# A change to a kernel

A Trainium2 kernel in Tile for eight cores. Each change is traced through the code before it is run; then its result is given, and at the end why.

## The inputs

From the reference program:

~~~python
kernel_name = 'mk_macaron_d1_jaxref_r8_b2c473'
_drawn_inputs = setup_float32
def setup_float32(seed: int=0):
    np.random.seed(seed)
    _w = jnp.asarray
    def _L0_attn_setup():
        import jax, jax.numpy as jnp
        import numpy as np
        HIDDEN = 512
        HEAD_DIM = 128
        N_Q_HEADS = 32
        N_KV_HEADS = 8
        SLIDING_WINDOW = 128
        ROPE_THETA = 10000.0
        BATCH, SEQ = (1, 256)
        def _rope(t, pos):
            d = t.shape[-1]
            half = d // 2
            inv_freq = ROPE_THETA ** (-jnp.arange(half, dtype=jnp.float32) / half)
            ang = pos[:, None].astype(jnp.float32) * inv_freq[None, :]
            cos = jnp.cos(ang)[None, :, None, :]
            sin = jnp.sin(ang)[None, :, None, :]
            t1, t2 = (t[..., :half], t[..., half:])
            return jnp.concatenate([t1 * cos - t2 * sin, t1 * sin + t2 * cos], axis=-1)
        key = jax.random.key(0)
        ks = jax.random.split(key, 5)
        w_scale = HIDDEN ** (-0.5)
        return {'x': jax.random.normal(ks[0], (BATCH, SEQ, HIDDEN), jnp.float32), 'wq': jax.random.normal(ks[1], (HIDDEN, N_Q_HEADS * HEAD_DIM), jnp.float32) * w_scale, 'wk': jax.random.normal(ks[2], (HIDDEN, N_KV_HEADS * HEAD_DIM), jnp.float32) * w_scale, 'wv': jax.random.normal(ks[3], (HIDDEN, N_KV_HEADS * HEAD_DIM), jnp.float32) * w_scale, 'wo': jax.random.normal(ks[4], (N_Q_HEADS * HEAD_DIM, HIDDEN), jnp.float32) * w_scale}
    _L0_attn_in = _L0_attn_setup()
    def _L0_ffn_setup():
        import jax, jax.numpy as jnp
        import numpy as np
        B, S, D, O, E, R = (2, 512, 512, 512, 8, 16)
        TOP_K = 2
        SCALING = 32.0 / 16.0
        key = jax.random.key(0)
        k = jax.random.split(key, 6)
        x = jax.random.normal(k[0], (B, S, D), dtype=jnp.float32)
        W_base = jax.random.normal(k[1], (O, D), dtype=jnp.float32) * 0.02
        b_base = jax.random.normal(k[2], (O,), dtype=jnp.float32) * 0.02
        W_router = jax.random.normal(k[3], (E, D), dtype=jnp.float32) * 0.01
        lora_A = jax.random.normal(k[4], (E, R, D), dtype=jnp.float32) * (1.0 / np.sqrt(D))
        lora_B = jax.random.normal(k[5], (E, O, R), dtype=jnp.float32) * 0.02
        return {'x': x, 'W_base': W_base, 'b_base': b_base, 'W_router': W_router, 'lora_A': lora_A, 'lora_B': lora_B}
    _L0_ffn_in = _L0_ffn_setup()
    _d = {'L0_attn_x': _L0_attn_in['x'], 'L0_attn_wq': _L0_attn_in['wq'], 'L0_attn_wk': _L0_attn_in['wk'], 'L0_attn_wv': _L0_attn_in['wv'], 'L0_attn_wo': _L0_attn_in['wo'], 'L0_ffn_W_base': _L0_ffn_in['W_base'], 'L0_ffn_b_base': _L0_ffn_in['b_base'], 'L0_ffn_W_router': _L0_ffn_in['W_router'], 'L0_ffn_lora_A': _L0_ffn_in['lora_A'], 'L0_ffn_lora_B': _L0_ffn_in['lora_B']}
    _x0 = _d['L0_attn_x']
    _d['L0_attn_x'] = jax.random.normal(jax.random.fold_in(jax.random.key(0), 1), (4, 256, 512), dtype=_x0.dtype)
    del _x0
    return _d
def setup_float32(seed=0):
    import zlib
    import numpy as np
    out = dict(_drawn_inputs(seed))
    spreads = {}
    factors = {}
    for name, (base, spread) in spreads.items():
        noise = np.random.default_rng([zlib.crc32(name.encode()), seed]).standard_normal(out[name].shape)
        drawn = base * np.exp(spread * noise) if base else spread * noise
        out[name] = jnp.asarray(drawn.astype(out[name].dtype))
    for name, factor in factors.items():
        out[name] = (out[name] * factor).astype(out[name].dtype)
    return out
def setup_inputs():
    return {k: jnp.asarray(v).astype(jnp.bfloat16) for k, v in setup_float32(0).items()}
~~~

## The kernel

This version passes the check below.

~~~python
import numpy as np
from concourse import bass, mybir
from concourse.masks import make_identity
from concourse.libnrt import (
    PhysicalAddress,
    get_dma_mask_from_physical,
    logical_to_physical_core_id,
)
F32 = mybir.dt.float32
BF16 = mybir.dt.bfloat16
U32 = mybir.dt.uint32
U16 = mybir.dt.uint16
ALU = mybir.AluOpType
ACTF = mybir.ActivationFunctionType
AX = mybir.AxisListType
POOL = mybir.EngineType.Pool
D = 512
NH = 16
NG = 4
EPS = 1e-5
NEG = -1.0e30
def input_shard_spec():
    b = ("core_a", "core_b")
    return {
        "L0_attn_x": (b, None, None),
        "L0_attn_wq": (None, "hbm"),
        "L0_attn_wk": (None, "hbm"),
        "L0_attn_wv": (None, "hbm"),
        "L0_attn_wo": ("hbm", None),
    }
def _bf16(a):
    import ml_dtypes
    return np.ascontiguousarray(a).astype(ml_dtypes.bfloat16)
def _tables():
    half = 64
    inv = 10000.0 ** (-np.arange(half, dtype=np.float64) / half)
    ang = np.arange(256, dtype=np.float64)[None, :] * inv[:, None]
    cos = np.concatenate([np.cos(ang), np.cos(ang)], 0)
    sin = np.concatenate([np.sin(ang), -np.sin(ang)], 0)
    sm = 128 ** -0.5
    i = np.arange(128)
    low = i[None, :] <= i[:, None]
    rope = np.concatenate([cos, sin, cos * sm, sin * sm], 1)
    masks = np.concatenate([np.ones((128, 128)), low.T.astype(np.float64), np.where(low, 0.0, NEG)], 1)
    return _bf16(np.concatenate([rope, masks], 1)), (~low).astype(np.uint16)
def _phys(arm, rank):
    base = arm.logical - arm.logical % 8
    return logical_to_physical_core_id(base + rank, arm.node_id_4, trn_type="TRN2")
def _route(arm, src, dst):
    ps, pd = _phys(arm, src), _phys(arm, dst)
    return PhysicalAddress.from_phys(pd), get_dma_mask_from_physical(ps, pd)
def kernel(tc, ins, outs):
    from contextlib import ExitStack
    nc = tc.nc
    x_d = ins["L0_attn_x"]
    wq_d, wk_d, wv_d, wo_d = (ins["L0_attn_" + n] for n in ("wq", "wk", "wv", "wo"))
    wb_d, bb_d, wr_d = ins["L0_ffn_W_base"], ins["L0_ffn_b_base"], ins["L0_ffn_W_router"]
    la_d, lb_d = ins["L0_ffn_lora_A"], ins["L0_ffn_lora_B"]
    out = outs[0]
    tabs, mask_u = _tables()
    tab_t = nc.inline_tensor(tabs, name="rope_and_masks")
    msk_t = nc.inline_tensor(mask_u, name="prev_mask")
    with ExitStack() as st:
        sb = st.enter_context(tc.sbuf_pool(name="sb", bufs=1))
        wk_ = st.enter_context(tc.sbuf_pool(name="work", bufs=2))
        ps = st.enter_context(tc.psum_pool(name="ps", bufs=1))
        def work(shape, dt, tag, bufs=None):
            kw = {} if bufs is None else {"bufs": bufs}
            return wk_.tile(shape, dt, tag=tag, name=tag, **kw)
        def psum(shape, tag, dt=F32):
            return ps.tile(shape, dt, tag=tag, name=tag, bufs={"q": 2, "s": 3, "t": 1, "o": 1, "y": 1}[tag])
        fin = [sb.tile([128, 3, n], BF16, name=f"fin{i}") for i, n in enumerate((D, D // 2, D // 2))]
        rcv = [sb.tile([128, D], BF16, name=f"rcv{t}") for t in range(2)]
        idn = sb.tile([128, 128], BF16, name="idn")
        hot = sb.tile([128, 256], BF16, name="hot")
        nc.vector.memset(hot[:], 0.5)
        make_identity(nc, idn[:])
        for f in fin:
            nc.vector.memset(f[:], 0.0)
        cc = st.enter_context(
            tc.collective(
                replica_groups=[list(range(8))],
                shared_outs=[fin[0][:], fin[1][:], fin[2][:], rcv[0][:], rcv[1][:]],
                sems=5,
            )
        )
        x_sb = sb.tile([128, 2, D], BF16, name="x_sb")
        wb_sb = sb.tile([128, 4, D], BF16, name="wb_sb")
        la_sb = sb.tile([128, D], BF16, name="la_sb")
        wr_sb = sb.tile([8, D], BF16, name="wr_sb")
        bb_bc = sb.tile([128, D], BF16, name="bb_bc")
        lb_sb = sb.tile([128, 4, 8, 16], BF16, name="lb_sb")
        ctab = sb.tile([128, 4 * 256 + 3 * 128], BF16, name="ctab")
        msk = sb.tile([128, 128], U16, name="msk")
        wk_sb = sb.tile([128, 4, D], BF16, name="wk_sb")
        wv_sb = sb.tile([128, 4, D], BF16, name="wv_sb")
        wq_sb = sb.tile([128, 4, 2048], BF16, name="wq_sb")
        wo_sb = sb.tile([128, NH, D], BF16, name="wo_sb")
        def load_wq(q):
            nc.sync.dma_start(
                out=wq_sb[:, :, q * 512 : (q + 1) * 512],
                in_=wq_d[:, q * 512 : (q + 1) * 512].rearrange("(k p) n -> p k n", p=128),
            )
        def load_wo(q):
            nc.sync.dma_start(
                out=wo_sb[:, q * 4 : (q + 1) * 4, :],
                in_=wo_d[q * 512 : (q + 1) * 512, :].rearrange("(h p) n -> p h n", p=128),
            )
        nc.sync.dma_start(out=x_sb[:, 0, :], in_=x_d[0, 0:128, :])
        nc.sync.dma_start(out=la_sb[:], in_=la_d[:, :, :].rearrange("e r d -> (e r) d"))
        nc.sync.dma_start(out=wb_sb[:], in_=wb_d[:, :].rearrange("(c p) d -> p c d", p=128))
        nc.sync.dma_start(out=bb_bc[:], in_=bb_d[:].rearrange("(a o) -> a o", a=1).to_broadcast([128, D]))
        nc.sync.dma_start(out=x_sb[:, 1, :], in_=x_d[0, 128:256, :])
        for c in range(4):
            nc.sync.dma_start(out=lb_sb[:, c], in_=lb_d[:, c * 128 : (c + 1) * 128, :].rearrange("e p r -> p e r"))
        nc.sync.dma_start(out=wk_sb[:], in_=wk_d[:, :].rearrange("(k p) n -> p k n", p=128))
        nc.sync.dma_start(out=ctab[:], in_=tab_t[:, :])
        load_wq(0)
        nc.sync.dma_start(out=wv_sb[:], in_=wv_d[:, :].rearrange("(k p) n -> p k n", p=128))
        load_wq(1)
        load_wq(2)
        load_wo(0)
        nc.sync.dma_start(out=msk[:], in_=msk_t[:, :])
        load_wq(3)
        load_wo(1)
        load_wo(2)
        load_wo(3)
        def bcast(a, n):
            return a.rearrange("p (o s) -> p o s", o=1).to_broadcast([128, n, a.shape[-1]])
        def rope_tab(j, t):
            return ctab[:, j * 256 + t * 128 : j * 256 + (t + 1) * 128]
        ONELOW, ADDM = ctab[:, 1024:1280], ctab[:, 1280:1408]
        IDN = idn[:]
        nc.gpsimd.dma_start(out=wr_sb[:], in_=wr_d[:, :])
        nc.scalar.preload_act_table_set("natural_log_exp_and_others")
        iota = sb.tile([128, 8], F32, name="iota")
        nc.gpsimd.iota(iota[:], [[1, 8]], base=0, channel_multiplier=0, allow_small_or_imprecise_dtypes=True)
        cb = sb.tile([128, 2], F32, name="cb")
        nc.vector.memset(cb[:, 0:1], EPS)
        nc.vector.memset(cb[:, 1:2], 1.0)
        wbT = sb.tile([128, 4, D], BF16, name="wbT")
        aT = sb.tile([128, 4, 136], BF16, name="aT")
        bT = sb.tile([128, D], BF16, name="bT")
        bh = sb.tile([128, D], F32, name="bh")
        def keep_warm(n, cols=256, bank="y"):
            pt = psum([128, 512], bank)
            for _ in range(n):
                nc.tensor.matmul(pt[:, 0:cols], hot[:, 0:128], hot[:, 0:cols], start=True, stop=True)
        def stats(src, tag):
            mv = moments(src, tag)
            return mv, rstd(mv, tag)
        def moments(src, tag):
            s6 = work([128, 6], F32, "s6" + tag)
            mv = work([128, 2], F32, "mv" + tag)
            nc.vector.bn_stats(s6[:], src)
            nc.vector.bn_aggr(mv[:], s6[:])
            return mv
        def rstd(mv, tag):
            rs = work([128, 1], F32, "rs" + tag)
            nc.scalar.activation(rs[:], mv[:, 1:2], ACTF.Ln, bias=cb[:, 0:1])
            nc.scalar.activation(rs[:], rs[:], ACTF.Exp, scale=-0.5)
            return rs
        def transpose_z(z, dst, banks, first=0):
            n = 4 // len(banks)
            for b, tag in enumerate(banks):
                pt = psum([128, n, 128], tag, BF16)
                for k in range(n):
                    c = (b * n + k) * 128
                    nc.tensor.transpose(pt[:, k, :], z[:, c : c + 128], IDN)
                (nc.vector.tensor_copy if b != first else nc.scalar.copy)(dst[:, b * n : (b + 1) * n], pt[:])
        class Ffn:
            def __init__(self, xin, xbias, xout, tag, banks):
                self.xin, self.xbias, self.xout, self.tag = xin, xbias, xout, tag
                self.bz, self.bh, self.bt, self.bb = banks
            def stat(self):
                self.moments()
                self.rstd()
            def moments(self):
                self.mv = moments(self.xin, self.tag)
            def rstd(self):
                self.rs = rstd(self.mv, self.tag)
            def center(self):
                self.z = work([128, D], BF16, "z", bufs=3)
                nc.vector.tensor_scalar(self.z[:], self.xin, self.mv[:, 0:1], None, ALU.subtract)
            def norm(self, first=0):
                self.zT = work([128, 4, 128], BF16, "zT")
                transpose_z(self.z, self.zT[:], self.bz, first)
            def route(self):
                self.ph = ph = psum([128, 136], self.bh)
                for k in range(4):
                    nc.tensor.matmul(ph[:], self.zT[:, k, :], aT[:, k, :], start=k == 0, stop=k == 3)
            def top2(self):
                ph = self.ph
                lg = work([128, 8], F32, "lg")
                mx = work([128, 8], F32, "mx")
                mi = work([128, 8], U32, "mi")
                mf = work([128, 2], F32, "mf")
                dl = work([128, 1], F32, "dl")
                w1 = work([128, 1], F32, "w1")
                e2 = work([128, 8], F32, "e2")
                df = work([128, 8], F32, "df")
                we = work([128, 8], F32, "we")
                nc.vector.tensor_copy(lg[:], ph[:, 128:136])
                nc.vector.max(mx[:], lg[:])
                nc.vector.tensor_sub(dl[:], mx[:, 1:2], mx[:, 0:1])
                self.r = lg, mx, mi, mf, w1, e2, df, we
                self.dl = dl
            def soft(self):
                w1 = self.r[4]
                nc.scalar.activation(w1[:], self.dl[:], ACTF.Exp, scale=self.rs[:])
                nc.scalar.activation(w1[:], w1[:], ACTF.Ln, bias=cb[:, 1:2])
                nc.scalar.activation(w1[:], w1[:], ACTF.Exp, scale=-1.0)
            def gate(self, between=None):
                lg, mx, mi, mf, w1, e2, df, we = self.r
                nc.vector.max_index(mi[:], mx[:], lg[:])
                if between:
                    between()
                nc.vector.tensor_copy(mf[:], mi[:, 0:2])
                nc.vector.tensor_scalar(e2[:], iota[:], mf[:, 1:2], None, ALU.is_equal)
                nc.vector.scalar_tensor_tensor(df[:], iota[:], mf[:, 0:1], e2[:], ALU.is_equal, ALU.subtract)
            def gate_pool(self):
                lg, mx, mi, mf, w1, e2, df, we = self.r
                e1 = work([128, 8], F32, "e1")
                nc.vector.max_index(mi[:], mx[:], lg[:])
                nc.gpsimd.tensor_copy(mf[:], mi[:, 0:2])
                nc.gpsimd.tensor_scalar(e2[:], iota[:], mf[:, 1:2], None, ALU.is_equal)
                nc.gpsimd.tensor_scalar(e1[:], iota[:], mf[:, 0:1], None, ALU.is_equal)
                nc.gpsimd.tensor_sub(df[:], e1[:], e2[:])
                nc.gpsimd.tensor_scalar(df[:], df[:], w1[:], None, ALU.mult)
                nc.gpsimd.tensor_add(we[:], df[:], e2[:])
            def weigh(self):
                lg, mx, mi, mf, w1, e2, df, we = self.r
                nc.vector.scalar_tensor_tensor(we[:], df[:], w1[:], e2[:], ALU.mult, ALU.add)
                self.scale_lora()
            def scale_lora(self):
                ph, we = self.ph, self.r[-1]
                self.hw = hw = work([128, 8, 16], BF16, "hw")
                nc.vector.tensor_mul(
                    hw[:],
                    ph[:, 0:128].rearrange("p (e r) -> p e r", e=8),
                    we[:].rearrange("p (e o) -> p e o", o=1).to_broadcast([128, 8, 16]),
                )
            def base(self, ks=range(4)):
                if 0 in ks:
                    self.pb = psum([128, D], self.bb)
                for k in ks:
                    nc.tensor.matmul(self.pb[:], self.zT[:, k, :], wbT[:, k, :], start=k == 0, stop=False)
            def lora(self):
                self.lora_turn()
                self.lora_copy()
            def lora_turn(self):
                self.pt = psum([128, 128], self.bt, BF16)
                nc.tensor.transpose(self.pt[:], self.hw[:].rearrange("p e r -> p (e r)"), IDN)
            def lora_copy(self):
                self.hT = work([128, 128], BF16, "hT")
                nc.scalar.copy(self.hT[:], self.pt[:])
            def base_half(self, i):
                pb = psum([128, 256], "q")
                for k in range(4):
                    nc.tensor.matmul(pb[:], self.zT[:, k, :], wbT[:, k, i * 256 : i * 256 + 256], start=k == 0, stop=False)
                return pb
            def finish_half(self, i, pb):
                cols = slice(i * 256, i * 256 + 256)
                nc.tensor.matmul(pb[:], self.hT[:], bT[:, cols], start=False, stop=True)
                nc.vector.scalar_tensor_tensor(x3h[i][:], pb[:], self.rs[:], self.xbias[:, cols], ALU.mult, ALU.add)
            def finish(self):
                nc.tensor.matmul(self.pb[:], self.hT[:], bT[:], start=False, stop=True)
                nc.vector.scalar_tensor_tensor(self.xout, self.pb[:], self.rs[:], self.xbias, ALU.mult, ALU.add)
        x1 = [sb.tile([128, D], F32, name=f"x1_{t}") for t in range(2)]
        x2 = [sb.tile([128, D], F32, name=f"x2_{t}") for t in range(2)]
        x3 = [sb.tile([128, D], BF16, name="x3_0"), None]
        xb = [sb.tile([128, D], F32, name=f"xb_{t}") for t in range(2)]
        xc = [sb.tile([128, D], F32, name=f"xc_{t}") for t in range(2)]
        z2T = [sb.tile([128, 4, 128], BF16, name=f"z2T_{t}") for t in range(2)]
        kr = [sb.tile([128, NG, 128], BF16, name=f"kr_{t}") for t in range(2)]
        v0 = sb.tile([128, D], BF16, name="v0")
        dv = sb.tile([128, D], BF16, name="dv")
        n2 = {}
        mv2 = {}
        def stat2(t):
            mv2[t] = moments(x1[t][:], "n")
        def rstd2(t):
            n2[t] = mv2[t], rstd(mv2[t], "n")
        z2 = {}
        def center2(t):
            mv, rs = n2[t]
            z2[t] = work([128, D], BF16, "z", bufs=3)
            nc.vector.tensor_scalar(z2[t][:], x1[t][:], mv[:, 0:1], rs[:], ALU.subtract, ALU.mult)
        def norm2(t, banks):
            transpose_z(z2[t], z2T[t][:], banks)
        class Rope:
            def __init__(self, t, dst, tab):
                self.cos, self.sin = bcast(rope_tab(tab, t), 4), bcast(rope_tab(tab + 1, t), 4)
                self.dst = dst
            def evac(self, pq):
                self.qb = work([128, 4, 128], BF16, "qb", bufs=3)
                nc.scalar.copy(self.qb[:], pq[:])
            def low(self, eng):
                self.rb = work([128, 4, 128], BF16, "rb", bufs=4)
                eng.tensor_mul(self.rb[0:64], self.qb[64:128], self.sin[64:128])
            def high(self, eng):
                eng.tensor_mul(self.rb[64:128], self.qb[0:64], self.sin[0:64])
            def cosine(self):
                self.ra = work([128, 4, 128], BF16, "ra", bufs=4)
                nc.vector.tensor_mul(self.ra[:], self.qb[:], self.cos)
            def add(self):
                nc.vector.tensor_add(self.dst, self.ra[:], self.rb[:])
        def project(pq, w, c0, t, heads):
            for hh in heads:
                c = c0 + hh * 128
                for k in range(4):
                    nc.tensor.matmul(pq[:, hh, :], w[:, k, c : c + 128], z2T[t][:, k, :], start=k == 0, stop=k == 3)
        rk = [Rope(t, kr[t][:], 2) for t in range(2)]
        def K(t, bank):
            pk = psum([128, 4, 128], bank)
            project(pk, wk_sb, 0, t, range(4))
            rk[t].evac(pk)
        def V(t, bank):
            pv = psum([128, D], bank)
            for k in range(4):
                nc.tensor.matmul(pv[:], z2T[t][:, k, :], wv_sb[:, k, :], start=k == 0, stop=k == 3)
            if t == 0:
                nc.scalar.copy(v0[:], pv[:])
            else:
                nc.vector.tensor_sub(dv[:], pv[:], v0[:])
        qr, pq, rq, pn, pT, oT, sc, nm, pe, ls = {}, {}, {}, {}, {}, {}, {}, {}, {}, {}
        def Q(u, half):
            t, g = divmod(u, 4)
            if half == 0:
                pq[u] = psum([128, 4, 128], "q")
            project(pq[u], wq_sb, g * 512, t, range(half * 2, half * 2 + 2))
            if half == 1:
                qr[u] = work([128, 4, 128], BF16, "qr", bufs=4)
                rq[u] = Rope(t, qr[u][:], 0)
                rq[u].evac(pq[u])
        def S(j):
            t, pr = divmod(j, 8)
            g = pr // 2
            u = j // 2
            q = qr[u]
            hs = (pr % 2) * 2
            if t == 0:
                s = psum([128, 2, 128], "s")
                nc.tensor.matmul(s[:], IDN, bcast(ADDM, 2), start=True, stop=False, skip_group_check=True)
                for hh in range(2):
                    nc.tensor.matmul(s[:, hh, :], q[:, hs + hh, :], kr[0][:, g, :], start=False, stop=True, skip_group_check=True)
                sc[j] = s[:]
            else:
                s = psum([128, 2, 256], "s")
                for hh in range(2):
                    for b in range(2):
                        nc.tensor.matmul(s[:, hh, b * 128 : (b + 1) * 128], q[:, hs + hh, :], kr[b][:, g, :], start=True, stop=True)
                sc[j] = s[:, :, 128:256]
                sc[j, 0] = s[:, :, 0:128]
        def M0(j):
            if j >= 8:
                nc.vector.copy_predicated(sc[j], bcast(msk[:], 2), sc[j, 0])
        def M1(j):
            nm[j] = work([128, 2], F32, "nm", bufs=4)
            nc.vector.tensor_reduce(nm[j][:], sc[j], AX.X, ALU.max, negate=True)
        def E(j):
            pe[j] = work([128, 2, 128], BF16, "p", bufs=4)
            ls[j] = work([128, 2], F32, "l", bufs=4)
            for hh in range(2):
                nc.scalar.activation(
                    pe[j][:, hh, :], sc[j][:, hh, :], ACTF.Exp, bias=nm[j][:, hh : hh + 1], accum_out=ls[j][:, hh : hh + 1]
                )
        def N(j):
            if j >= 16:
                return
            ri = work([128, 2], F32, "ri", bufs=4)
            nc.vector.reciprocal(ri[:], ls[j][:])
            pn[j] = work([128, 2, 128], BF16, "pn", bufs=4)
            nc.gpsimd.tensor_mul(pn[j][:], pe[j][:], ri[:].rearrange("p (a o) -> p a o", o=1).to_broadcast([128, 2, 128]))
        def T(j):
            t = j // 8
            pt = psum([128, 2, 128], "q" if j > 8 and j % 2 else "t", BF16)
            for hh in range(2):
                nc.tensor.transpose(pt[:, hh, :], pn[j][:, hh, :], IDN)
            pT[j] = work([128, t + 1, 2, 128], BF16, f"pT{t}", bufs=3)
            if t == 0:
                nc.vector.tensor_copy(pT[j][:, 0], pt[:])
            else:
                nc.vector.tensor_mul(
                    pT[j][:],
                    pt[:].rearrange("p (o h) s -> p o h s", o=1).to_broadcast([128, 2, 2, 128]),
                    ONELOW.rearrange("p (k o s) -> p k o s", k=2, o=1).to_broadcast([128, 2, 2, 128]),
                )
        po = {}
        def PV(j):
            t, pr = divmod(j, 8)
            g = pr // 2
            po[j] = psum([128, 2, 128], "q" if j > 8 and j % 2 else "o")
            nc.tensor.matmul(po[j][:], v0[:, g * 128 : (g + 1) * 128], pT[j][:, 0], start=True, stop=t == 0)
            if t:
                nc.tensor.matmul(po[j][:], dv[:, g * 128 : (g + 1) * 128], pT[j][:, 1], start=False, stop=True)
        def O(j):
            oT[j] = work([128, 2, 128], BF16, "oT", bufs=3)
            nc.scalar.copy(oT[j][:], po[j][:])
        y = {}
        def W(j):
            t, pr = divmod(j, 8)
            if pr == 0:
                y[t] = psum([128, D], "y")
            for hh in range(2):
                h = pr * 2 + hh
                nc.tensor.matmul(y[t][:], oT[j][:, hh, :], wo_sb[:, h, :], start=h == 0, stop=h == NH - 1)
        y_sb = [sb.tile([128, D], BF16, name=f"y_sb{t}") for t in range(2)]
        xy = [sb.tile([128, D], F32, name=f"xy{t}") for t in range(2)]
        exch_inc = {}
        def send(t):
            nc.scalar.copy(y_sb[t][:], y[t][:])
            for arm in tc.SwitchCoreId([POOL]):
                rank = arm.logical % 8
                pa, mask = _route(arm, rank, rank ^ 1)
                cc.remote_dma(
                    rcv[t][:], y_sb[t][:], remote_sem=cc.sems[t],
                    pid=pa.pnc, routing_id=pa.rid, dma_engine_mask=mask,
                )
            exch_inc[t] = bin(mask).count("1")
        def keep(t):
            (nc.vector if t else nc.gpsimd).tensor_add(xy[t][:], x1[t][:], y_sb[t][:])
        def receive(t):
            cc.wait_inc(cc.sems[t], exch_inc[t], acquire=[rcv[t][:]])
            if t == 0:
                nc.vector.tensor_add(x2[t][:], xy[t][:], rcv[t][:])
                return
            f = f2[1]
            sm = work([128, 1], F32, "sm")
            nm = work([128, 1], F32, "nmean")
            va = work([128, 1], F32, "va")
            sq = work([128, D], BF16, "sq")
            f.rs = work([128, 1], F32, "rs_last")
            f.z = work([128, D], BF16, "z", bufs=3)
            nc.vector.scalar_tensor_tensor(x2[t][:], rcv[t][:], 1.0, xy[t][:], ALU.mult, ALU.add, accum_out=sm[:])
            nc.vector.tensor_scalar(nm[:], sm[:], -1.0 / D, None, ALU.mult)
            nc.vector.tensor_scalar(f.z[:], x2[t][:], nm[:], None, ALU.add)
            nc.scalar.activation(sq[:], x2[t][:], ACTF.Square, bias=nm[:], accum_out=va[:])
            last["va"] = va
        last = {}
        def last_rstd():
            rs = f2[1].rs
            nc.scalar.activation(rs[:], last["va"][:], ACTF.Ln, bias=cb[:, 0:1], scale=1.0 / D)
            nc.scalar.activation(rs[:], rs[:], ACTF.Exp, scale=-0.5)
        def bias(t):
            nc.gpsimd.tensor_add(xc[t][:], x2[t][:], bh[:])
        x3h = [sb.tile([128, 256], BF16, name=f"x3h{i}") for i in range(2)]
        cuts = [
            (x3[0], slice(0, 128), slice(0, D)),
            (x3h[0], slice(128, 256), slice(0, 256)),
            (x3h[1], slice(128, 256), slice(256, 512)),
        ]
        def give(*which):
            for arm in tc.SwitchCoreId([POOL]):
                rank = arm.logical % 8
                if rank >= 2:
                    pa, mask = _route(arm, rank, 0)
                    half = slice(rank % 2 * 64, rank % 2 * 64 + 64)
                    for i in which:
                        cc.remote_dma(
                            fin[i][half, rank // 2 - 1, :], cuts[i][0][half, :], remote_sem=cc.sems[2 + i],
                            pid=pa.pnc, routing_id=pa.rid, dma_engine_mask=mask,
                        )
            for i in which:
                src, rows, cols = cuts[i]
                nc.scalar.dma_start(out=out[0, rows, cols], in_=src[:])
        def take(i):
            src, rows, cols = cuts[i]
            for arm in tc.SwitchCoreId([POOL]):
                rank = arm.logical % 8
                if rank == 0:
                    total = sum(bin(_route(arm, r, 0)[1]).count("1") for r in range(2, 8))
                    cc.wait_inc(cc.sems[2 + i], total, acquire=[fin[i][:]])
            nc.sync.dma_start(out=out[1:4, rows, cols].rearrange("b p d -> p b d"), in_=fin[i][:])
        st.enter_context(tc.manual_schedule())
        pool, dve = nc.gpsimd, nc.vector
        f1 = [
            Ffn(x_sb[:, 0, :], xb[0][:], x1[0][:], "a0", ("t", "s", "t", "q")),
            Ffn(x_sb[:, 1, :], xb[1][:], x1[1][:], "a1", ("o", "s", "o", "y")),
        ]
        f2 = [
            Ffn(x2[0][:], xc[0][:], x3[0][:], "c0", ("s", "s", "s", "q")),
            Ffn(x2[1][:], xc[1][:], None, "c1", ("st", "s", "o", "q")),
        ]
        def wb_turn(k, copy):
            pw = psum([128, 4, 128], "s", BF16)
            for c in range(4):
                nc.tensor.transpose(pw[:, c, :], wb_sb[:, c, k * 128 : (k + 1) * 128], IDN)
            src = pw[:].rearrange("p a b -> p (a b)")
            if copy == "dve":
                nc.vector.tensor_scalar(wbT[:, k, :], src, 0.5, None, ALU.mult)
            else:
                nc.scalar.mul(wbT[:, k, :], src, 0.5)
        keep_warm(11)
        f1[0].stat()
        f1[0].center()
        pt = psum([128, 4, 136], "y", BF16)
        for k in range(4):
            nc.tensor.transpose(pt[:, k, 0:128], la_sb[:, k * 128 : (k + 1) * 128], IDN)
        for k in range(4):
            nc.tensor.transpose(pt[:, k, 128:136], wr_sb[:, k * 128 : (k + 1) * 128], IDN[0:8, 0:8])
        nc.scalar.copy(aT[:], pt[:])
        keep_warm(3, 128, "o")
        f1[0].norm(first=1)
        wb_turn(0, "act")
        wb_turn(1, "dve")
        f1[0].route()
        f1[0].top2()
        f1[0].soft()
        f1[0].gate(lambda: wb_turn(2, "dve"))
        wb_turn(3, "act")
        f1[0].base(range(3))
        f1[0].weigh()
        pool.tensor_scalar(bh[:], bb_bc[:], 0.5, None, ALU.mult)
        pool.tensor_add(xb[0][:], x_sb[:, 0, :], bh[:])
        pool.tensor_add(xb[1][:], x_sb[:, 1, :], bh[:])
        pt = psum([128, 4, 128], "o", BF16)
        for c in range(4):
            nc.tensor.transpose(pt[:, c, :], lb_sb[:, c].rearrange("p e r -> p (e r)"), IDN)
        f1[0].base(range(3, 4))
        f1[0].lora_turn()
        nc.scalar.copy(bT[:], pt[:].rearrange("p a b -> p (a b)"))
        f1[0].lora_copy()
        f1[1].stat()
        f1[1].center()
        f1[0].finish()
        f1[1].norm()
        f1[1].route()
        f1[1].base()
        stat2(0)
        rstd2(0)
        f1[1].top2()
        center2(0)
        f1[1].soft()
        f1[1].gate()
        norm2(0, "ts")
        f1[1].weigh()
        pk = psum([128, 4, 128], "s")
        project(pk, wk_sb, 0, 0, range(2))
        f1[1].lora_turn()
        f1[1].lora_copy()
        project(pk, wk_sb, 0, 0, range(2, 4))
        rk[0].evac(pk)
        f1[1].finish()
        table = {}
        def at(i, slot, *fs):
            table.setdefault((i, slot), []).extend(fs)
        def run(i, slot):
            for f in table.get((i, slot), ()):
                f()
        for u in range(8):
            hi = dve
            at(2 * u - 8, "q", lambda u=u: Q(u, 0))
            at(2 * u - 7, "q", lambda u=u: Q(u, 1))
            at(2 * u - 6, "rope" if u < 6 else "q", lambda u=u: rq[u].low(pool), lambda u=u, hi=hi: rq[u].high(hi), lambda u=u: rq[u].cosine())
            at(2 * u - 5 if u else -6, "rope" if u < 6 else "q", lambda u=u: rq[u].add())
            if u == 0:
                at(-6, "rope", lambda: stat2(1))
        at(-8, "rope", lambda: rk[0].low(pool), lambda: rk[0].high(dve), lambda: rk[0].cosine())
        at(-8, "rope", lambda: rk[0].add())
        at(-5, "x", lambda: V(0, "q"))
        at(-5, "rope", lambda: rstd2(1))
        at(-3, "rope", lambda: center2(1))
        at(-2, "x", lambda: norm2(1, "t"))
        at(-1, "x", lambda: K(1, "y"))
        at(1, "rope", lambda: rk[1].low(pool), lambda: rk[1].high(dve), lambda: rk[1].cosine())
        at(2, "rope", lambda: rk[1].add())
        at(5, "x", lambda: V(1, "q"))
        at(9, "x", lambda: keep(0))
        at(13, "x", lambda: receive(0))
        at(14, "x", lambda: f2[0].moments(), lambda: f2[0].center())
        def on(f, j):
            if 0 <= j < 16:
                f(j)
        for i in range(-8, 17):
            on(O, i - 1)
            on(E, i + 3)
            on(N, i + 2)
            on(S, i + 4)
            run(i, "q")
            on(M0, i + 4)
            if i < 4:
                on(M1, i + 4)
                run(i, "rope")
                on(T, i + 1)
            else:
                on(T, i + 1)
                on(M1, i + 4)
                run(i, "rope")
            if i < 8:
                on(W, i - 1)
                run(i, "x")
                on(PV, i)
            else:
                on(PV, i)
                on(W, i - 1)
                run(i, "x")
            run(i, "y")
            if i == 8:
                send(0)
        send(1)
        bias(0)
        f2[0].norm(first=1)
        f2[0].rstd()
        keep(1)
        f2[0].route()
        f2[0].top2()
        f2[0].soft()
        f2[0].gate_pool()
        f2[0].base()
        keep_warm(3, 256, "s")
        receive(1)
        bias(1)
        f2[0].scale_lora()
        f2[1].norm()
        f2[0].lora_turn()
        f2[0].lora_copy()
        last_rstd()
        f2[1].route()
        f2[0].finish()
        give(0)
        f2[1].top2()
        f2[1].soft()
        f2[1].gate()
        pb = [f2[1].base_half(i) for i in range(2)]
        keep_warm(4, 256, "s")
        f2[1].weigh()
        f2[1].lora()
        take(0)
        for i in range(2):
            f2[1].finish_half(i, pb[i])
        give(1, 2)
        take(1)
        take(2)
~~~

## The check

Each version is built for the chip and then run in the instruction-level simulator with its race detector on. The run must end, and the outputs must be finite and agree with the reference within bounds. A version can fail by a data race, a semaphore race, a deadlock, NaN or inf, wrong values, a read of memory that it has not written, or a refusal by the build. The simulator fills memory that was never written with NaN and refuses most reads of bytes that still belong to an earlier tile. Tile gives a tile its slot at its first write; tiles of one tag take their slots in the order in which the code first writes them, while other ready work may be reordered; a deadlock over slots is found when the kernel is built.

## Change 1, to the kernel above

~~~diff
--- before.py
+++ after.py
@@ -142,6 +142,9 @@
         aT = sb.tile([128, 4, 136], BF16, name="aT")
         bT = sb.tile([128, D], BF16, name="bT")
         bh = sb.tile([128, D], F32, name="bh")
+        na = sb.tile([128, 136], F32, name="na")
+        aTc = sb.tile([128, 4, 136], BF16, name="aTc")
+        ncw = sb.tile([128, D], F32, name="ncw")
         def keep_warm(n, cols=256, bank="y"):
             pt = psum([128, 512], bank)
             for _ in range(n):
@@ -169,7 +172,8 @@
                     nc.tensor.transpose(pt[:, k, :], z[:, c : c + 128], IDN)
                 (nc.vector.tensor_copy if b != first else nc.scalar.copy)(dst[:, b * n : (b + 1) * n], pt[:])
         class Ffn:
-            def __init__(self, xin, xbias, xout, tag, banks):
+            def __init__(self, xin, xbias, xout, tag, banks, wa=aT):
+                self.wa = wa
                 self.xin, self.xbias, self.xout, self.tag = xin, xbias, xout, tag
                 self.bz, self.bh, self.bt, self.bb = banks
             def stat(self):
@@ -185,10 +189,23 @@
             def norm(self, first=0):
                 self.zT = work([128, 4, 128], BF16, "zT")
                 transpose_z(self.z, self.zT[:], self.bz, first)
+            def turn(self):
+                self.zT = work([128, 4, 128], BF16, "zT")
+                n = 4 // len(self.bz)
+                for b, tag in enumerate(self.bz):
+                    pt = psum([128, n, 128], tag, BF16)
+                    for k in range(n):
+                        c = (b * n + k) * 128
+                        nc.tensor.transpose(pt[:, k, :], self.xin[:, c : c + 128], IDN)
+                    nc.scalar.copy(self.zT[:, b * n : (b + 1) * n], pt[:])
+            def recenter(self):
+                mr = work([128, 1], F32, "mr")
+                nc.vector.tensor_mul(mr[:], self.mv[:, 0:1], self.rs[:])
+                nc.vector.scalar_tensor_tensor(self.xbias, ncw[:], mr[:], self.xbias, ALU.mult, ALU.add)
             def route(self):
                 self.ph = ph = psum([128, 136], self.bh)
                 for k in range(4):
-                    nc.tensor.matmul(ph[:], self.zT[:, k, :], aT[:, k, :], start=k == 0, stop=k == 3)
+                    nc.tensor.matmul(ph[:], self.zT[:, k, :], self.wa[:, k, :], start=k == 0, stop=k == 3)
             def top2(self):
                 ph = self.ph
                 lg = work([128, 8], F32, "lg")
@@ -267,7 +284,7 @@
                 nc.tensor.matmul(self.pb[:], self.hT[:], bT[:], start=False, stop=True)
                 nc.vector.scalar_tensor_tensor(self.xout, self.pb[:], self.rs[:], self.xbias, ALU.mult, ALU.add)
         x1 = [sb.tile([128, D], F32, name=f"x1_{t}") for t in range(2)]
-        x2 = [sb.tile([128, D], F32, name=f"x2_{t}") for t in range(2)]
+        x2 = [sb.tile([128, D], BF16, name=f"x2_{t}") for t in range(2)]
         x3 = [sb.tile([128, D], BF16, name="x3_0"), None]
         xb = [sb.tile([128, D], F32, name=f"xb_{t}") for t in range(2)]
         xc = [sb.tile([128, D], F32, name=f"xc_{t}") for t in range(2)]
@@ -406,7 +423,7 @@
                 h = pr * 2 + hh
                 nc.tensor.matmul(y[t][:], oT[j][:, hh, :], wo_sb[:, h, :], start=h == 0, stop=h == NH - 1)
         y_sb = [sb.tile([128, D], BF16, name=f"y_sb{t}") for t in range(2)]
-        xy = [sb.tile([128, D], F32, name=f"xy{t}") for t in range(2)]
+        xy = [sb.tile([128, D], BF16, name=f"xy{t}") for t in range(2)]
         exch_inc = {}
         def send(t):
             nc.scalar.copy(y_sb[t][:], y[t][:])
@@ -422,28 +439,13 @@
             (nc.vector if t else nc.gpsimd).tensor_add(xy[t][:], x1[t][:], y_sb[t][:])
         def receive(t):
             cc.wait_inc(cc.sems[t], exch_inc[t], acquire=[rcv[t][:]])
-            if t == 0:
-                nc.vector.tensor_add(x2[t][:], xy[t][:], rcv[t][:])
-                return
-            f = f2[1]
-            sm = work([128, 1], F32, "sm")
-            nm = work([128, 1], F32, "nmean")
-            va = work([128, 1], F32, "va")
-            sq = work([128, D], BF16, "sq")
-            f.rs = work([128, 1], F32, "rs_last")
-            f.z = work([128, D], BF16, "z", bufs=3)
-            nc.vector.scalar_tensor_tensor(x2[t][:], rcv[t][:], 1.0, xy[t][:], ALU.mult, ALU.add, accum_out=sm[:])
-            nc.vector.tensor_scalar(nm[:], sm[:], -1.0 / D, None, ALU.mult)
-            nc.vector.tensor_scalar(f.z[:], x2[t][:], nm[:], None, ALU.add)
-            nc.scalar.activation(sq[:], x2[t][:], ACTF.Square, bias=nm[:], accum_out=va[:])
-            last["va"] = va
-        last = {}
-        def last_rstd():
-            rs = f2[1].rs
-            nc.scalar.activation(rs[:], last["va"][:], ACTF.Ln, bias=cb[:, 0:1], scale=1.0 / D)
-            nc.scalar.activation(rs[:], rs[:], ACTF.Exp, scale=-0.5)
-        def bias(t):
-            nc.gpsimd.tensor_add(xc[t][:], x2[t][:], bh[:])
+            nc.vector.tensor_add(x2[t][:], xy[t][:], rcv[t][:])
+        def with_bias(t):
+            nc.gpsimd.tensor_add(xc[t][:], x1[t][:], bh[:])
+        def with_own(t):
+            nc.gpsimd.tensor_add(xc[t][:], xc[t][:], y_sb[t][:])
+        def with_peer(t):
+            nc.gpsimd.tensor_add(xc[t][:], xc[t][:], rcv[t][:])
         x3h = [sb.tile([128, 256], BF16, name=f"x3h{i}") for i in range(2)]
         cuts = [
             (x3[0], slice(0, 128), slice(0, D)),
@@ -479,8 +481,8 @@
             Ffn(x_sb[:, 1, :], xb[1][:], x1[1][:], "a1", ("o", "s", "o", "y")),
         ]
         f2 = [
-            Ffn(x2[0][:], xc[0][:], x3[0][:], "c0", ("s", "s", "s", "q")),
-            Ffn(x2[1][:], xc[1][:], None, "c1", ("st", "s", "o", "q")),
+            Ffn(x2[0][:], xc[0][:], x3[0][:], "c0", ("s", "s", "s", "q"), aTc),
+            Ffn(x2[1][:], xc[1][:], None, "c1", ("st", "s", "o", "q"), aTc),
         ]
         def wb_turn(k, copy):
             pw = psum([128, 4, 128], "s", BF16)
@@ -525,6 +527,14 @@
         f1[1].center()
         f1[0].finish()
         f1[1].norm()
+        pt = psum([128, 136], "t")
+        for k in range(4):
+            nc.tensor.matmul(pt[:], hot[:, 0:128], aT[:, k, :], start=k == 0, stop=k == 3)
+        nc.scalar.mul(na[:], pt[:], -2.0 / D)
+        pool.tensor_add(aTc[:], aT[:], bcast(na[:], 4))
+        pcw = psum([128, D], "q")
+        for k in range(4):
+            nc.tensor.matmul(pcw[:], hot[:, 0:128], wbT[:, k, :], start=k == 0, stop=k == 3)
         f1[1].route()
         f1[1].base()
         stat2(0)
@@ -534,6 +544,7 @@
         f1[1].soft()
         f1[1].gate()
         norm2(0, "ts")
+        nc.scalar.mul(ncw[:], pcw[:], -2.0)
         f1[1].weigh()
         pk = psum([128, 4, 128], "s")
         project(pk, wk_sb, 0, 0, range(2))
@@ -567,8 +578,11 @@
         at(2, "rope", lambda: rk[1].add())
         at(5, "x", lambda: V(1, "q"))
         at(9, "x", lambda: keep(0))
-        at(13, "x", lambda: receive(0))
-        at(14, "x", lambda: f2[0].moments(), lambda: f2[0].center())
+        at(-4, "x", lambda: with_bias(0), lambda: with_bias(1))
+        at(13, "q", lambda: with_own(0))
+        at(13, "x", lambda: receive(0), lambda: with_peer(0))
+        at(14, "x", lambda: f2[0].moments(), lambda: f2[0].turn())
+        at(15, "x", lambda: f2[0].route(), lambda: f2[0].top2(), lambda: f2[0].gate())
         def on(f, j):
             if 0 <= j < 16:
                 f(j)
@@ -599,26 +613,23 @@
             if i == 8:
                 send(0)
         send(1)
-        bias(0)
-        f2[0].norm(first=1)
+        with_own(1)
+        f2[0].base()
         f2[0].rstd()
+        f2[0].soft()
+        f2[0].recenter()
         keep(1)
-        f2[0].route()
-        f2[0].top2()
-        f2[0].soft()
-        f2[0].gate_pool()
-        f2[0].base()
-        keep_warm(3, 256, "s")
-        receive(1)
-        bias(1)
-        f2[0].scale_lora()
-        f2[1].norm()
-        f2[0].lora_turn()
-        f2[0].lora_copy()
-        last_rstd()
-        f2[1].route()
+        f2[0].weigh()
+        f2[0].lora()
         f2[0].finish()
         give(0)
+        receive(1)
+        with_peer(1)
+        keep_warm(6, 256, "s")
+        f2[1].turn()
+        f2[1].moments()
+        f2[1].rstd()
+        f2[1].route()
         f2[1].top2()
         f2[1].soft()
         f2[1].gate()
@@ -626,6 +637,7 @@
         keep_warm(4, 256, "s")
         f2[1].weigh()
         f2[1].lora()
+        f2[1].recenter()
         take(0)
         for i in range(2):
             f2[1].finish_half(i, pb[i])
~~~

### Trace

1. The hunks, in order.
 - New `sb` tiles: `na` [128,136] F32, `aTc` [128,4,136] BF16, `ncw` [128,512] F32.
 - `Ffn` gains `wa=aT`; `route` multiplies by `self.wa`.
 - New `turn` (transposes raw `xin`, ACT copies to `zT`) and `recenter` (tag `mr`, edits `xbias` in place).
 - `x2` and `xy` become BF16.
 - `receive` keeps only the wait and one add. `bias`, `last_rstd` and the special t=1 path go; `with_bias`, `with_own` and `with_peer` (Pool, into `xc`) come.
 - `f2` uses `aTc`.
 - After `f1[1].norm()`: matmuls into a "t" tile and a "q" tile (`pcw`), producing `na`, `aTc` and later `ncw`.
 - Table: `with_bias` at -4, `with_own(0)` at 13 "q", `receive(0)`/`with_peer(0)` at 13 "x", `moments`/`turn` at 14, `route`/`top2`/`gate` at 15.
 - The tail is reordered: `give(0)` now precedes `receive(1)`.

2. Algebra of the folded centring. `hot` is 0.5, so the "t" tile holds 0.5·colsum(aT) on every partition. Times `-2.0 / D` that is -mean over the 512 rows, and `aTc = aT + bcast(na)` gives x·aTc = (x-m)·aT. `pcw` is 0.5·colsum(wbT), so `ncw = -2·pcw = -colsum(wbT)`. `recenter` adds `ncw·(m·rs)` to `xbias`; `finish` computes `pb·rs + xbias`, hence rs·(x·wbT - m·colsum). Both 0.5 factors (in `wbT`, in `hot`) are accounted for. The values agree.

3. Are `aT` and `wbT` complete when summed? `nc.scalar.copy(aT[:], pt[:])` fills all of `aT`, and `wb_turn(0..3)` all four k slices of `wbT`; both precede the new matmuls in the code. `wa=aT` is evaluated after `aT` is created.

4. Legality. `pool.tensor_add(aTc[:], aT[:], bcast(na[:], 4))` reads only SBUF; the broadcast is [128,4,136], equal to `aT`. PSUM reads of the two sums are by ACT (`nc.scalar.mul`). The Trainium skill's PSUM page bars GpSimd from PSUM, and no new Pool operand lies there. The "t" tile needs 136·4 = 544 bytes and `pcw` 512·4 = 2048, each within one bank. `turn` transposes BF16 `x2` with BF16 `IDN` into BF16 PSUM, so the dtypes match; that is what the BF16 change of `x2` serves.

5. Slots before the loop. "t" has one buffer: `f1[0].lora_turn` (read by `lora_copy`), then the sum (read by the `na` mul), then `norm2(0, "ts")`. Each reader is written before the next tile. "q" has two: `f1[0].pb`, then `pcw`, then `Q(0)` at i=-8. Could `pcw` block a Q tile? `nc.scalar.mul(ncw[:], pcw[:], -2.0)` stands before the loop; it only waits for the finished matmuls. No block.

6. "s" slots late in the loop (three buffers). `S(15)` comes at i=11, and `E(15)` at i=12 is its last reader. At i=14 `turn` takes the slot of S(13), at i=15 `ph` that of S(14), `lora_turn` that of S(15). `keep_warm(6, 256, "s")` follows into the `turn` slot, whose ACT copy is earlier. `f2[1].turn` takes the `ph` slot, released by `weigh`, which precedes `lora`; `f2[1].route` takes the `lora_turn` slot after `lora_copy`; `keep_warm(4)` reuses the warm slot. No reader stands behind the allocation that needs it.

7. "q" slots late. T(15) at i=14, PV(15) at i=15, then `f2[0].base` after `send(1)`, taking T(15)'s slot, already read by the DVE multiply. The two `base_half` tiles take those of PV(15) (read by `O(15)` at i=16) and `pb` (read by `finish`). "y", "o" and "t" get no new late holder beyond `f2[1].turn`'s "t", free after T(14). `zT` has two slots: f1[0], f1[1], f2[0], f2[1]; `f2[0].base` is the last reader of its tile and precedes `f2[1].turn`.

8. Does PE waiting for the peer inside the loop create a cross-core cycle? `turn` at i=14 needs `x2[0]`, hence the partner's `send(0)` at i=8, which needs nothing received. `send(1)` comes later on both cores, but `receive(0)` does not depend on it. `give(0)` now precedes `receive(1)` and needs only x3[0], formed from exchange 0 and local data. `receive(1)` needs the partner's `send(1)`, placed ahead of both. Rank 0's `take(0)` needs the gives of ranks 2 to 7. The chain is acyclic.

9. Semaphores: `cc.sems[t]` and the counts in `exch_inc` are untouched, with one wait per semaphore as before. Moving `give(0)` changes no increment; it still signals `cc.sems[2]`.

10. Pool now reads `rcv[t]` alongside DVE. Is that read ordered after the remote write? `cc.wait_inc(..., acquire=[rcv[t][:]])` is written before both `tensor_add(x2...)` and `with_peer`, and names the whole buffer. The tracked access history therefore orders both readers behind it. Nothing writes `rcv` afterwards, so two concurrent readers are harmless.

11. The chain on `xc`. `with_bias` at -4: `x1[0]`, `x1[1]` and `bh` are all written before the loop. `with_own(0)` at 13: `y_sb[0]` is written by `send(0)` at i=8. `with_own(1)` follows `send(1)`. `with_peer` follows the acquire. `recenter` (DVE) then reads and writes `xc`, and `finish` reads it. For t=1, `recenter` stands before `finish_half`. The Trainium skill warns that consecutive Pool instructions do not order the Q7 cores, but each core here rereads its own partitions, and Tile tracks these dependencies anyway. The DVE-Pool handoff on `xc` is a tracked tile dependency too.

12. Removed names. `f.rs` for f2[1] now comes from `rstd`, `mv` from `moments`; both precede `soft` and `recenter`. For f2[0] `top2` and `gate` need no `rs`; `w1` is first written by `soft` and read by `weigh` after it; `we` is written in `weigh`. No call to `bias` or `last_rstd` remains. `mv` and `rs` keep private tags "c0" and "c1".

13. Precision. `x2` is rounded twice to BF16 (`xy`, then the sum), where one BF16 rounding of z existed. The residual path through `xc` stays F32. Row means of these random activations should be small, so uncentred BF16 loses little, and `bn_stats` already took BF16 input in f1. A near tie in routing could flip on some row, but the LoRA term (weights 0.02) is small beside the residual. The exact bound is not printed; this remains the residual risk.

14. Weighing. No ordering, slot or legality fault was found. The riskiest new access is Pool's read of `rcv[t]` in `with_peer`, closed by `acquire=[rcv[t][:]]`; the riskiest numeric change is BF16 `x2`. The forecast is that the version passes.

Verdict before the run: it passes the check (chance of passing: 85 in 100).

### Result

The version passed the check.

## Why change 1 passed

A near version failed with a data race:

~~~text
concourse.bass_interp.WorkerRaceCondition: Worker process crashed during simulation: 2 (exit code 1), 3 (exit code 1), 4 (exit code 1), 6 (exit code 1)
Worker 3 raised bass_rust.RaceCondition: Multi-core race on rcv0_106: prior op issued by core 3, current op issued by core 2 (detected on core 2)
READ(rcv0_106) without proper synchronization with prior op WRITE(rcv0_106) that updates collective_0_88 to 16, but this READ only waited on collective_0_88 >= 0.
[cut]
~~~

From that version to this one:

~~~diff
--- before.py
+++ after.py
@@ -580,6 +580,6 @@
         at(9, "x", lambda: keep(0))
         at(-4, "x", lambda: with_bias(0), lambda: with_bias(1))
-        at(13, "q", lambda: with_own(0), lambda: with_peer(0))
-        at(13, "x", lambda: receive(0))
+        at(13, "q", lambda: with_own(0))
+        at(13, "x", lambda: receive(0), lambda: with_peer(0))
         at(14, "x", lambda: f2[0].moments(), lambda: f2[0].turn())
         at(15, "x", lambda: f2[0].route(), lambda: f2[0].top2(), lambda: f2[0].gate())
~~~

The riskiest spot is the new Pool reader of the receive buffer, `nc.gpsimd.tensor_add(xc[t][:], xc[t][:], rcv[t][:])` in `with_peer`. It is safe only because `receive(0)`, and with it `cc.wait_inc(cc.sems[t], exch_inc[t], acquire=[rcv[t][:]])`, comes before it in the code's order.

The deciding rule is a settled fact about the tools: `cc.wait_inc` by default executes nothing. It declares a count; of this core's accesses of the acquired buffers, the later ones in the code's order wait for it and the earlier ones do not.

The loop calls `run(i, "q")` near its top and `run(i, "x")` further down. The near version put `with_peer(0)` in slot "q" of i = 13 and `receive(0)` in slot "x" of the same trip, so the read was written before the declaration. That matches the message: a READ of `rcv0_106` on core 2, after core 3's WRITE that takes `collective_0_88` to 16, "only waited on collective_0_88 >= 0". The two cores are partners under `rank ^ 1`. The reading instruction is not named; likely it is `with_peer(0)`, the only reader of `rcv[0]` placed ahead of the declaration.

This version lists `receive(0), lambda: with_peer(0)` in slot "x", and for t = 1 `receive(1)` stands directly before `with_peer(1)`. In the kernel before the change the only reader of `rcv[0]` sat inside `receive` after the call.

On a chip. No chip run of this version is shown, and a pass in the simulator leaves that open.

The trace in hindsight. The forecast was right. Step 10 decided it: it asked whether Pool's read of `rcv[t]` follows the remote write, and closed that with the `acquire` call "written before both" readers. The near run bears out that this order in the code matters. The recounts agree: 544 and 2048 bytes in step 4, the "s" slots S(13), S(14), S(15) in step 6, T(15) at i = 14 and PV(15) at i = 15 in step 7. Step 13 rested on estimates of row means and LoRA size, with the bound left out; the pass settles that doubt for these inputs, and the slot and deadlock questions of steps 5 to 8 for the build and simulator.

To carry over. When a change adds a reader of a remotely written buffer or moves one between schedule slots, check that the reader is traced after the `cc.wait_inc` that names the buffer in `acquire=`. Follow the order in which the loop runs its slots, since an earlier slot of the same trip gets no wait.
